# Splitting the feed-forward weight rounding on GpSimd in two, and moving the last tile's quantise and output chain to the Vector engine

A Trainium2 kernel in raw Bass, reviewed for correctness before it was run.

## The reference

~~~python
import numpy as np
import jax
import jax.numpy as jnp
def _softmax(x, axis=-1):
    return jax.nn.softmax(x, axis=axis)
def _gelu(x):
    return jax.nn.gelu(x, approximate=True)
def _silu(x):
    return jax.nn.silu(x)
def _sigmoid(x):
    return jax.nn.sigmoid(x)
def _layernorm(x, axis=-1, eps=1e-05):
    m = jnp.mean(x, axis=axis, keepdims=True)
    v = jnp.var(x, axis=axis, keepdims=True)
    return (x - m) / jnp.sqrt(v + eps)
def _scatter_add(tgt, idx, src, axis=0):
    return tgt.at[idx].add(src)
def _segment_sum(src, seg, n):
    return jax.ops.segment_sum(src, seg, n)
kernel_name = 'mk_flamingo_gated_d1_seqx_r4_157ac0'
def setup_inputs(seed: int=0):
    np.random.seed(seed)
    _w = jnp.asarray
    def _rec_inputs():
        import jax
        import jax.numpy as jnp
        _rk = jax.random.key(seed)
        x = -0.000125 + 0.9999 * jax.random.normal(jax.random.fold_in(_rk, 1), (32, 128, 512), jnp.float32)
        _lenS = 128 - jax.random.randint(jax.random.fold_in(_rk, 7), (32,), 0, max(1, 128 // 4) + 1, jnp.int32)
        _lenS2 = 128 - jax.random.randint(jax.random.fold_in(_rk, 8), (32,), 0, max(1, 128 // 4) + 1, jnp.int32)
        _ctx_2048P = jax.random.normal(jax.random.fold_in(_rk, 11), (32, 16, 512), jnp.float32)
        _ctx_2048c = jax.random.dirichlet(jax.random.fold_in(_rk, 511), 0.3 * jnp.ones((16,), jnp.float32), (32, 128))
        _ctx_2048t = jnp.einsum('bsk,bkd->bsd', _ctx_2048c, _ctx_2048P)
        _ctx_2048t = _ctx_2048t * jax.lax.rsqrt(jnp.mean(jnp.square(_ctx_2048t)) + 1e-12) * 0.953939
        ctx_2048 = -1.52775e-05 + 0.999936 * (_ctx_2048t + 0.3 * jax.random.normal(jax.random.fold_in(_rk, 611), (32, 128, 512), jnp.float32))
        _g = jax.random.normal(jax.random.fold_in(_rk, 9001), (2, 1), jnp.float32)
        _g = jnp.sign(_g) * jnp.maximum(jnp.abs(_g), 1.0) + (_g == 0) * 1.0
        g_xattn = _g[0]
        g_ffn = _g[1]
        return (x, ctx_2048, g_xattn, g_ffn)
    x, ctx_2048, g_xattn, g_ffn = _rec_inputs()
    def _L0_xattn_setup():
        import jax, jax.numpy as jnp
        import numpy as np
        B, S, D, H = (4, 1024, 512, 16)
        HD = D // H
        key = jax.random.key(seed)
        ks = jax.random.split(key, 12)
        sc = 1.0 / np.sqrt(D)
        inp = {'q': jax.random.normal(ks[0], (B, S, D), jnp.float32), 'k': jax.random.normal(ks[1], (B, S, D), jnp.float32), 'v': jax.random.normal(ks[2], (B, S, D), jnp.float32), 'Wq': jax.random.normal(ks[3], (D, D), jnp.float32) * sc, 'bq': jnp.zeros((D,), jnp.float32), 'Wk': jax.random.normal(ks[4], (D, D), jnp.float32) * sc, 'bk': jnp.zeros((D,), jnp.float32), 'Wv': jax.random.normal(ks[5], (D, D), jnp.float32) * sc, 'bv': jnp.zeros((D,), jnp.float32), 'Wo': jax.random.normal(ks[6], (D, D), jnp.float32) * sc, 'bo': jnp.zeros((D,), jnp.float32)}
        return inp
    _L0_xattn_all = _L0_xattn_setup()
    _L0_xattn_in = {k: v for k, v in _L0_xattn_all.items() if k in ('Wq', 'bq', 'Wk', 'bk', 'Wv', 'bv', 'Wo', 'bo')}
    del _L0_xattn_all
    def _L0_ffn_setup():
        import jax, jax.numpy as jnp
        import numpy as np
        BLOCK = 16
        F8_MAX = 448.0
        F4_MAX = 6.0
        def round_e2m1(x):
            s = jnp.sign(x)
            a = jnp.clip(jnp.abs(x), 0.0, F4_MAX)
            r_lo = jnp.round(a * 2.0) * 0.5
            r_mid = jnp.round(a)
            r_hi = jnp.round(a * 0.5) * 2.0
            return s * jnp.where(a < 2.0, r_lo, jnp.where(a < 4.0, r_mid, r_hi))
        def quantize_nvfp4(x, tensor_scale=None):
            M, K = x.shape
            if tensor_scale is None:
                tensor_scale = jnp.abs(x).max() / (F8_MAX * F4_MAX)
            xb = x.reshape(M, K // BLOCK, BLOCK)
            block_amax = jnp.abs(xb).max(axis=-1)
            bs = block_amax / (F4_MAX * tensor_scale)
            bs_q = jnp.clip(bs, 0.0, F8_MAX).astype(jnp.float8_e4m3fn).astype(jnp.float32)
            denom = jnp.where(bs_q == 0.0, 1.0, bs_q) * tensor_scale
            xq = round_e2m1(xb / denom[..., None])
            return (xq, bs_q, tensor_scale)
        key = jax.random.key(seed)
        k1, k2, k3 = jax.random.split(key, 3)
        B, S, K, N = (4, 512, 512, 512)
        x = jax.random.normal(k1, (B, S, K), dtype=jnp.float32)
        weight = jax.random.normal(k2, (N, K), dtype=jnp.float32) * 0.02
        bias = jax.random.normal(k3, (N,), dtype=jnp.float32) * 0.01
        x_tensor_scale = jnp.float32(5.5 / (F8_MAX * F4_MAX))
        return {'x': x, 'weight': weight, 'bias': bias, 'x_tensor_scale': x_tensor_scale}
    _L0_ffn_all = _L0_ffn_setup()
    _L0_ffn_in = {k: v for k, v in _L0_ffn_all.items() if k in ('weight', 'bias', 'x_tensor_scale')}
    del _L0_ffn_all
    return {'x': x, 'ctx_2048': ctx_2048, 'g_xattn': g_xattn, 'g_ffn': g_ffn, 'L0_xattn_Wq': _L0_xattn_in['Wq'], 'L0_xattn_bq': _L0_xattn_in['bq'], 'L0_xattn_Wk': _L0_xattn_in['Wk'], 'L0_xattn_bk': _L0_xattn_in['bk'], 'L0_xattn_Wv': _L0_xattn_in['Wv'], 'L0_xattn_bv': _L0_xattn_in['bv'], 'L0_xattn_Wo': _L0_xattn_in['Wo'], 'L0_xattn_bo': _L0_xattn_in['bo'], 'L0_ffn_weight': _L0_ffn_in['weight'], 'L0_ffn_bias': _L0_ffn_in['bias'], 'L0_ffn_x_tensor_scale': _L0_ffn_in['x_tensor_scale']}
def reference(x, ctx_2048, g_xattn, g_ffn, L0_xattn_Wq, L0_xattn_bq, L0_xattn_Wk, L0_xattn_bk, L0_xattn_Wv, L0_xattn_bv, L0_xattn_Wo, L0_xattn_bo, L0_ffn_weight, L0_ffn_bias, L0_ffn_x_tensor_scale):
    import jax
    import jax.numpy as jnp
    def _L0_xattn_ref(q, k, v, Wq, bq, Wk, bk, Wv, bv, Wo, bo):
        import jax, jax.numpy as jnp
        import numpy as np
        B, S, D, H = (4, 1024, 512, 16)
        HD = D // H
        bs, sl, nf = q.shape
        Q = (q @ Wq.T + bq).reshape(bs, sl, H, HD)
        K = (k @ Wk.T + bk).reshape(bs, sl, H, HD)
        V = (v @ Wv.T + bv).reshape(bs, sl, H, HD)
        score = jnp.einsum('bshd,bsgd->bshg', Q, K)
        weight = jax.nn.softmax(score, axis=-1)
        attn = jnp.einsum('bshg,bsgd->bshd', weight, V).reshape(bs, sl, nf)
        return attn @ Wo.T + bo
    def _L0_ffn_ref(x, weight, bias, x_tensor_scale):
        import jax, jax.numpy as jnp
        import numpy as np
        BLOCK = 16
        F8_MAX = 448.0
        F4_MAX = 6.0
        def round_e2m1(x):
            s = jnp.sign(x)
            a = jnp.clip(jnp.abs(x), 0.0, F4_MAX)
            r_lo = jnp.round(a * 2.0) * 0.5
            r_mid = jnp.round(a)
            r_hi = jnp.round(a * 0.5) * 2.0
            return s * jnp.where(a < 2.0, r_lo, jnp.where(a < 4.0, r_mid, r_hi))
        def quantize_nvfp4(x, tensor_scale=None):
            M, K = x.shape
            if tensor_scale is None:
                tensor_scale = jnp.abs(x).max() / (F8_MAX * F4_MAX)
            xb = x.reshape(M, K // BLOCK, BLOCK)
            block_amax = jnp.abs(xb).max(axis=-1)
            bs = block_amax / (F4_MAX * tensor_scale)
            bs_q = jnp.clip(bs, 0.0, F8_MAX).astype(jnp.float8_e4m3fn).astype(jnp.float32)
            denom = jnp.where(bs_q == 0.0, 1.0, bs_q) * tensor_scale
            xq = round_e2m1(xb / denom[..., None])
            return (xq, bs_q, tensor_scale)
        wq, ws, w_tensor_scale = quantize_nvfp4(weight)
        output_scale = x_tensor_scale * w_tensor_scale
        x2d = x.reshape(-1, x.shape[-1])
        xq, xs, _ = quantize_nvfp4(x2d, x_tensor_scale)
        xdq = xq * xs[..., None]
        wdq = wq * ws[..., None]
        out = jnp.einsum('mbk,nbk->mn', xdq, wdq) * output_scale + bias
        return out.reshape(*x.shape[:-1], out.shape[-1])
    x = x + jnp.tanh(g_xattn[0]) * _L0_xattn_ref(_layernorm(x, axis=-1), ctx_2048, ctx_2048, L0_xattn_Wq, L0_xattn_bq, L0_xattn_Wk, L0_xattn_bk, L0_xattn_Wv, L0_xattn_bv, L0_xattn_Wo, L0_xattn_bo)
    x = x + jnp.tanh(g_ffn[0]) * _L0_ffn_ref(_layernorm(x, axis=-1), L0_ffn_weight, L0_ffn_bias, L0_ffn_x_tensor_scale)
    return x
_drawn_inputs = setup_inputs
def setup_inputs(seed=0):
    import zlib
    import numpy as np
    out = dict(_drawn_inputs(seed))
    spreads = {'L0_xattn_bq': (0.0, 0.1),
     'L0_xattn_bk': (0.0, 0.1),
     'L0_xattn_bv': (0.0, 0.1),
     'L0_xattn_bo': (0.0, 0.1)}
    factors = {'L0_ffn_bias': 7.656}
    for name, (base, spread) in spreads.items():
        noise = np.random.default_rng([zlib.crc32(name.encode()), seed]).standard_normal(out[name].shape)
        drawn = base * np.exp(spread * noise) if base else spread * noise
        out[name] = jnp.asarray(drawn.astype(out[name].dtype))
    for name, factor in factors.items():
        out[name] = (out[name] * factor).astype(out[name].dtype)
    return out
~~~

## The kernel before

This version passed the check below.

Parts that the change does not touch are left out, as marked.

~~~python
from contextlib import ExitStack
import concourse.bass as bass
from concourse import mybir
F32 = mybir.dt.float32
F32R = mybir.dt.float32r
BF16 = mybir.dt.bfloat16
I32 = mybir.dt.int32
ALU = mybir.AluOpType
ACT = mybir.ActivationFunctionType
AX_X = mybir.AxisListType.X
UNROLL = 4
EPS = 1e-5
EXPONENT = 0x7F800000
F8_MAX, F4_MAX = 448.0, 6.0
MASKED = -1e30
class Tile:
    def __init__(self, n, k):
        self.n, self.k = n, k
    def __sub__(self, d):
        return Tile(self.n, self.k - d)
    def __add__(self, d):
        return Tile(self.n, self.k + d)
# ... lines 23 to 29 left out
def build(nc, x, ctx_in, g_xattn, g_ffn, Wq, bq, Wk, bk, Wv, bv, Wo, bo, Wf, bf, x_scale, out):
    NT, P, D = x.shape
    H, HD = 16, 32
    KC = D // P
    QD = 32
    NQ = P // QD
    NPI = 4
    PAIR = 2 * H
    BLK = 16
    NB = D // BLK
    LAST = NT + 2
    LOOP0 = 6
    LOOPS = (NT - 2 - LOOP0) // UNROLL
    LOOP1 = LOOP0 + UNROLL * LOOPS
    LN, QS = 5, 8
# ... lines 45 to 50 left out
    with ExitStack() as stack:
        def sb(name, shape, dt=F32):
            return stack.enter_context(nc.sbuf_tensor(name, shape, dt))
        def sem(name):
            return stack.enter_context(nc.semaphore(name))
# ... lines 56 to 80 left out
        QA = sb("QA", [P, 2, D])
        KA = sb("KA", [P, D])
        KBD = sb("KBD", [P, NQ, D])
        vN = sb("vN", [P, 2, D])
        v_dram = nc.dram_tensor("v_scratch", [2, P, D], F32, kind="Internal").ap()
        VV = sb("VV", [P, 2, D])
# ... lines 87 to 89 left out
        PT = sb("PT", [P, D])
        PBD = sb("PBD", [P, NQ, D])
# ... lines 92 to 118 left out
        banks = [stack.enter_context(nc.psum_tensor(f"bank{b}", [P, D], F32)) for b in range(8)]
        b_Wo, b_cT, b_Q, b_K, b_V, b_S, b_PV, b_oT = banks
        b_xT, b_F = b_oT, b_K
        WF_BANK = [b_K, b_Wo]
        b_dT = b_cT[:, 0:D // 2].bitcast(BF16)
        W_BANK = [0, 1, 2, 3, 4, 5, 6, 0, 5, 6, 0, 5, 0, 6, 0, 6]
# ... lines 125 to 129 left out
        v_in = [sem("v_in0"), sem("v_in1")]
        stored = [sem("stored0"), sem("stored1")]
        small_in, bq_in, bk_in, gbo_in, bv_in, gbf_in = sem("small_in"), sem("bq_in"), sem("bk_in"), sem("gbo_in"), sem("bv_in"), sem("gbf_in")
        w_in, wz = [sem(f"w_in{i}") for i in range(5)], sem("wz")
        set_pool, set_dve, set_act, set_pe = sem("set_pool"), sem("set_dve"), sem("set_act"), sem("set_pe")
        set_hi, set_lo, wq_dve, wq_pool = sem("set_hi"), sem("set_lo"), sem("wq_dve"), sem("wq_pool")
        set_wf, kbd_zero, pbd_zero = sem("set_wf"), sem("kbd_zero"), sem("pbd_zero")
        ln1_dve, ln1_ag, ln1_pow, xhat_ok, xb_ok = sem("ln1_dve"), sem("ln1_ag"), sem("ln1_pow"), sem("xhat_ok"), sem("xb_ok")
# ... lines 138 to 143 left out
        PV_mm, oN_ok, oT_mm, oT_hi, oT_lo = sem("PV_mm"), sem("oN_ok"), sem("oT_mm"), sem("oT_hi"), sem("oT_lo")
        Wo_mm, x1_ok, x1b_ok = sem("Wo_mm"), sem("x1_ok"), sem("x1b_ok")
        ln2_ag, ln2_std = sem("ln2_ag"), sem("ln2_std")
        ln2_dve, ln2_pow, xh2_ok, blk_ok = sem("ln2_dve"), sem("ln2_pow"), sem("xh2_ok"), sem("blk_ok")
        y_ok, ex_ok, cq_ok, sq_ok, rq_ok = sem("y_ok"), sem("ex_ok"), sem("cq_ok"), sem("sq_ok"), sem("rq_ok")
        xdq_ok, dT_mm, xdT_ok, F_mm = sem("xdq_ok"), sem("dT_mm"), sem("xdT_ok"), sem("F_mm")
        fs_ok, out_ok = sem("fs_ok"), sem("out_ok")
        def blocks(ap):
            return ap.rearrange("p (b k) -> p b k", k=BLK)
        def per_block(ap, nb=NB):
            return ap.unsqueeze(2).to_broadcast([P, nb, BLK])
        def groups(ap):
# ... lines 156 to 175 left out
        def _(sp):
            def load_w(i, w):
                sp.dma_start(wraw[i][:, :, :], w.rearrange("(a p) k -> p a k", p=P)).then_inc(w_in[i], 16)
            def dram_row(t):
                return t.index() if t.n is None else sp.snap(t.index())
            def load_x(t):
                src = x[dram_row(t), :, :]
# ... lines 183 to 206 left out
            def step(s):
# ... lines 208 to 214 left out
                if valid(t):
                    slot = t.k % 2
                    wait(sp, v_in[slot], t - 2, 16, 2)
                    sp.wait_ge(vN_ok, t.done())
                    sp.dma_start(v_dram[slot], vN[:, slot, :]).then_inc(v_out[slot], 16)
                    sp.wait_ge(v_out[slot], t.done(16, 2))
                    sp.dma_start(VV[:, slot, :].rearrange("p (q d) -> p q d", d=HD),
                                 v_dram[slot].rearrange("(q m) (g d) -> (m g) q d", m=2 * NQ, g=H))\
                        .then_inc(v_in[slot], 16)
                t = s - 3
                if valid(t):
                    dst = out[dram_row(t), :, :]
                    sp.wait_ge(out_ok, t.done())
                    sp.dma_start(dst, obuf[:, t.k % 2, :]).then_inc(stored[t.k % 2], 16)
            def drain():
                for s in range(NT, NT + 3):
                    step(Tile(None, s))
            steps(sp, step, drain)
            for slot in range(2):
                sp.wait_ge(stored[slot], 16 * (NT // 2))
        @block.gpsimd
        def _(pool):
# ... lines 237 to 246 left out
            def residual(t):
                wait(pool, x1_ok, t - 4)
                if t.n is None and t.k == 0:
                    pool.wait_ge(set_dve, 2)
                pool.tensor_tensor(xb[:, t.k % 4, :], xin[:, t.k % 2, :], gbo[:, :], ALU.add).then_inc(xb_ok, 1)
            def wait_normalise(t):
                pool.wait_ge(ln1_dve, t.done(LN))
                wait(pool, xT_mm, t - 2)
            def normalise(t):
                pool.tensor_scalar(xhat[:, t.k % 2, :], xin[:, t.k % 2, :], ln1[:, 11:12], ln1[:, 12:13],
                                   ALU.add, ALU.mult).then_inc(xhat_ok, 1)
            def round_y(t):
                pool.wait_ge(sq_ok, t.done())
                wait(pool, xdq_ok, t - 1)
                pool.tensor_tensor(rq[:, :], sq[:, :], cq[:, :], ALU.subtract).then_inc(rq_ok, 1)
            def normalise_P(t):
                pool.wait_ge(rec_ok, t.done())
                wait(pool, PT_ok, t - 1)
                pool.tensor_tensor(groups(pn[:, :]), groups(pe_[:, :]), per_group(srec[:, :]),
                                   ALU.mult).then_inc(pn_ok, 1)
            def bias_K(t):
                if t.n is None and t.k == 0:
                    pool.wait_ge(bias_ok, 2)
                pool.wait_ge(KA_ok, t.done())
                pool.tensor_tensor(KA[:, :], KA[:, :], bkA[:, :], ALU.add).then_inc(Kb_ok, 1)
            def ln2_start(t):
                first_rsqrt(t, ln2, ln2_dve, ln2_pow)
                wait(pool, out_ok, t - 2)
                if t.n is None and t.k == 0:
                    pool.wait_ge(set_dve, 3)
                pool.tensor_tensor(x1b[:, t.k % 2, :], x1[:, :], gbf[:, :], ALU.add).then_inc(x1b_ok, 1)
            def bias_Q(t):
                pool.wait_ge(QA_ok, t.done())
                pool.tensor_tensor(QA[:, t.k % 2, :], QA[:, t.k % 2, :], bqA[:, :], ALU.add).then_inc(Qb_ok, 1)
            def bias_V(t):
                pool.wait_ge(vraw_ok, t.done())
                if t.n is None and t.k == 0:
                    pool.wait_ge(bv_in, 16)
                pool.tensor_tensor(vN[:, t.k % 2, :], vN[:, t.k % 2, :], bvB[:, :], ALU.add).then_inc(vN_ok, 1)
            def over_scale(t):
                pool.wait_ge(blk_ok, t.done(QS))
                wait(pool, sq_ok, t - 1)
                pool.tensor_tensor(blocks(yq[:, :]), blocks(xh2[:, :]), per_block(blk[:, 7, :]),
                                   ALU.mult).then_inc(y_ok, 1)
            def output(t):
                pool.wait_ge(fs_ok, t.done())
                wait(pool, stored[t.k % 2], t - 2, 16, 2)
                pool.tensor_tensor(obuf[:, t.k % 2, :], fs[:, :], x1b[:, t.k % 2, :], ALU.add)\
                    .then_inc(out_ok, 1)
            def step(s):
                t = s + 1
                if valid(t):
                    first_rsqrt(t, ln1, ln1_dve, ln1_pow)
                    wait_normalise(t)
                if valid(s - 3):
                    round_y(s - 3)
                t = s + 1
                if valid(t):
                    normalise(t)
                    residual(t)
                if s.n is None and s.k == 0:
                    pool.wait_ge(set_pe, 3 * KC)
                    pool.memset(KBD[:, :, :], 0.0).then_inc(kbd_zero, 1)
                if s.n is None and s.k == 2:
                    pool.wait_ge(wq_dve, 4)
                    pool.tensor_tensor(wy, wy, wf, ALU.subtract).then_inc(wq_pool, 1)
                if valid(s - 1):
                    normalise_P(s - 1)
                if valid(s):
                    bias_K(s)
                if s.n is None and s.k == 1:
                    pool.wait_ge(wq_dve, 3)
                    pool.tensor_tensor(blocks(wy), blocks(wf), per_block(wb(7), KC * NB), ALU.mult)\
                        .then_inc(wq_pool, 1)
                if valid(s - 2):
                    ln2_start(s - 2)
                if valid(s):
                    bias_Q(s)
                    bias_V(s)
                if valid(s - 2):
                    over_scale(s - 2)
                if valid(s - 3):
                    output(s - 3)
            def drain():
                last = Tile(None, NT - 1)
                normalise_P(last)
                round_y(last - 2)
                ln2_start(last - 1)
                over_scale(last - 1)
                output(last - 2)
                ln2_start(last)
                round_y(last - 1)
                over_scale(last)
                output(last - 1)
                round_y(last)
                output(last)
            def behind_step0():
                pool.wait_ge(set_pe, 4 * KC)
                pool.memset(PBD[:, :, :], 0.0).then_inc(pbd_zero, 1)
                pool.wait_ge(wq_dve, 2)
                pool.partition_all_reduce(wst[:, 1:2], wst[:, 0:1], P, bass.bass_isa.ReduceOp.max)\
                    .then_inc(wq_pool, 1)
            first_rsqrt(T0, ln1, ln1_dve, ln1_pow)
            wait_normalise(T0)
            normalise(T0)
            residual(T0)
            steps(pool, step, drain, [behind_step0])
        @block.scalar
        def _(act):
            for dst, src in ((g2[:, 0:1], g_xattn), (g2[:, 1:2], g_ffn)):
                act.dma_start(dst, src.unsqueeze(0).to_broadcast([P, 1])).then_inc(small_in, 16)
            act.dma_start(ts[:, :], x_scale.to_broadcast([P, 1])).then_inc(small_in, 16)
            def high(i):
                for k in range(KC):
                    m = KC * i + k
                    act.wait_ge(set_pe, m + 1)
                    act.activation(WTh[i][:, k, :], banks[W_BANK[m]][:, :], ACT.Copy).then_inc(set_hi, 1)
            def high_x(t):
                act.wait_ge(xT_mm, t.done())
                wait(act, Q_mm, t - 1)
                act.activation(xTh[:, :], b_xT[:, :], ACT.Copy).then_inc(xT_hi, 1)
            def high_ctx(t):
                act.wait_ge(cT_mm, t.done())
                wait(act, V_mm, t - 1)
                act.activation(cTh[:, :], b_cT[:, :], ACT.Copy).then_inc(cT_hi, 1)
            def weight_f():
                for part, bank in enumerate(WF_BANK):
                    act.wait_ge(set_pe, 4 * KC + part + 1)
                    act.activation(WfT[:, 2 * part:2 * part + 2, :].rearrange("p a n -> p (a n)"),
                                   bank[:, :].bitcast(BF16), ACT.Copy).then_inc(set_wf, 1)
            def high_o(t):
# ... lines 378 to 384 left out
            def dequantised_T(t):
                act.wait_ge(dT_mm, t.done())
                wait(act, F_mm, t - 1)
                act.activation(xdT[:, :], b_dT, ACT.Copy).then_inc(xdT_ok, 1)
            def block_P(t):
                act.wait_ge(PT_ok, t.done())
                wait(act, PV_mm, t - 1)
                if t.n is None and t.k == 0:
                    act.wait_ge(pbd_zero, 1)
                for c in range(NQ):
                    q = slice(QD * c, QD * c + QD)
                    last = act.activation(PBD[q, c, :], PT[q, :], ACT.Copy)
                last.then_inc(PBD_ok, 1)
            def normalise2(t):
                act.wait_ge(ln2_std, t.done())
                wait(act, y_ok, t - 1)
                act.activation(xh2[:, :], x1[:, :], ACT.Identity, bias=ln2[:, 11:12],
                               scale=ln2[:, 12:13]).then_inc(xh2_ok, 1)
            def V_out(t):
                act.wait_ge(V_mm, t.done())
                wait(act, v_out[t.k % 2], t - 2, 16, 2)
                act.activation(vN[:, t.k % 2, :], b_V[:, :], ACT.Copy).then_inc(vraw_ok, 1)
            def scale_F(t):
                act.wait_ge(F_mm, t.done())
                wait(act, out_ok, t - 1)
                act.activation(fs[:, :], b_F[:, :], ACT.Copy, scale=oscale[:, :]).then_inc(fs_ok, 1)
            def last_tile(t):
                return t.n is None and t.k == NT - 1
            def block_K(t, j0, j1):
                if j0 == 0:
                    act.wait_ge(Kb_ok, t.done())
                    wait(act, S_mm, t - 1)
                    if t.n is None and t.k == 0:
                        act.wait_ge(kbd_zero, 1)
                for j in range(j0, j1):
                    q = slice(QD * j, QD * j + QD)
                    copy = act.activation(KBD[q, j, :], KA[q, :], ACT.Copy)
                if j1 == NQ:
                    copy.then_inc(KBD_ok, 1)
            def step(s):
# ... lines 425 to 430 left out
                if valid(s + 1):
                    high_x(s + 1)
                if s.n is None and s.k == 0:
                    high(3)
                if s.n is None and s.k == 3:
                    weight_f()
                if valid(s - 1):
                    block_P(s - 1)
                if valid(s - 2):
                    normalise2(s - 2)
                if valid(s):
                    block_K(s, 0, NQ if last_tile(s) else 1)
                if valid(s + 1):
                    high_ctx(s + 1)
                if valid(s):
                    V_out(s)
                if valid(s - 3):
                    scale_F(s - 3)
                if valid(s) and not last_tile(s):
                    block_K(s, 1, NQ)
            def drain():
                last = Tile(None, NT - 1)
                high_o(last - 1)
                exponential(last)
                block_P(last)
                normalise2(last - 1)
                dequantised_T(last - 2)
                high_o(last)
                scale_F(last - 2)
                normalise2(last)
                dequantised_T(last - 1)
                scale_F(last - 1)
                dequantised_T(last)
                scale_F(last)
            high_x(T0)
            high(0)
            act.wait_ge(small_in, 16 * 3)
            act.activation(tg[:, :], g2[:, :], ACT.Tanh).then_inc(set_act, 1)
            high(1)
            high_ctx(T0)
            high(2)
            steps(act, step, drain)
        @block.vector
        def _(dve):
            made = [0]
            def chain(ins):
                made[0] += 1
                ins.then_inc(wz, 1)
                dve.wait_ge(wz, made[0])
            def link(ins, signal, t, each, j):
                ins.then_inc(signal, 1)
                dve.wait_ge(signal, t.link(each, j))
            dve.memset(maskA[:, :], 0.0)
            chain(dve.memset(maskB[:, :], 0.0))
            for row, r in ((0, 0), (QD, 1)):
                dve.memset(maskA[row:row + 1, :].rearrange("p (c r h) -> p c r h", r=2, h=H)[:, :, r, :], 1.0)
                last = dve.memset(maskB[row:row + 1, :].rearrange("p (b r g) -> p b r g", r=2, g=H)[:, :, 1 - r, :],
                                  MASKED)
            last.then_inc(set_dve, 1)
            def biases():
                for raw, dst, landed in ((pe_, bqA, bq_in), (pn, bkA, bk_in)):
                    dve.wait_ge(landed, 16)
                    dve.transpose(by_token(dst[:, :]), by_head(raw[:, :])).then_inc(bias_ok, 1)
            def gated(bias_rows, landed, gate):
                dve.wait_ge(landed, 16)
                dve.wait_ge(set_act, 1)
                dve.tensor_scalar(bias_rows[:, :], bias_rows[:, :], gate, None, ALU.mult).then_inc(set_dve, 1)
            def low(i):
                for k in range(KC):
                    m = KC * i + k
                    dve.wait_ge(set_hi, m + 1)
                    dve.tensor_tensor(WTl[i][:, k, :], banks[W_BANK[m]][:, :], WTh[i][:, k, :].bitcast(F32),
                                      ALU.subtract).then_inc(set_lo, 1)
            def weight_max():
                dve.wait_ge(w_in[4], 16)
                chain(dve.tensor_reduce(wb(0), blocks(wf), AX_X, ALU.max, apply_absolute_value=True))
                dve.tensor_reduce(wst[:, 0:1], wb(0), AX_X, ALU.max).then_inc(wq_dve, 2)
            def weight_scales():
                dve.wait_ge(wq_pool, 1)
                chain(dve.tensor_scalar(wst[:, 2:3], wst[:, 1:2], 1.0 / (F8_MAX * F4_MAX), None, ALU.mult))
                chain(dve.tensor_scalar(wst[:, 3:4], wst[:, 2:3], F4_MAX, None, ALU.mult))
                chain(dve.reciprocal(wst[:, 4:5], wst[:, 3:4]))
                chain(dve.tensor_scalar(k6[:, 1:2], ts[:, :], F4_MAX, None, ALU.mult))
                dve.reciprocal(k6[:, 0:1], k6[:, 1:2])
                chain(dve.tensor_tensor(wst[:, 5:6], wst[:, 2:3], ts[:, :], ALU.mult))
                chain(dve.tensor_tensor(oscale[:, :], wst[:, 5:6], tg[:, 1:2], ALU.mult))
                chain(dve.tensor_scalar(wb(1), wb(0), wst[:, 4:5], F8_MAX, ALU.mult, ALU.min))
                chain(dve.tensor_scalar(wb(2).bitcast(I32), wb(1).bitcast(I32), EXPONENT, None, ALU.bitwise_and))
                chain(dve.tensor_scalar(wb(3), wb(2), 2.0 ** -6, 1.5 * 2.0 ** 20, ALU.max, ALU.mult))
                chain(dve.tensor_tensor(wb(4), wb(1), wb(3), ALU.add))
                chain(dve.tensor_tensor(wb(5), wb(4), wb(3), ALU.subtract))
                chain(dve.tensor_scalar(wb(6), wb(5), 2.0 ** -9, wst[:, 2:3], ALU.max, ALU.mult))
                dve.reciprocal(wb(7), wb(6)).then_inc(wq_dve, 1)
            def weight_values():
                dve.wait_ge(wq_pool, 2)
                chain(dve.tensor_scalar(wf.bitcast(I32), wy.bitcast(I32), EXPONENT, None, ALU.bitwise_and))
                chain(dve.tensor_scalar(wf, wf, 1.0, 1.5 * 2.0 ** 22, ALU.max, ALU.mult))
                dve.scalar_tensor_tensor(out=wy, in0=wy, scalar=-F4_MAX, in1=wf, op0=ALU.max, op1=ALU.add)\
                    .then_inc(wq_dve, 1)
            def weight_values_out():
                dve.wait_ge(wq_pool, 3)
                dve.scalar_tensor_tensor(out=blocks(wdq), in0=blocks(wy), scalar=F4_MAX, in1=per_block(wb(5), KC * NB),
                                         op0=ALU.min, op1=ALU.mult).then_inc(wq_dve, 1)
            def aggregate(t, w, links, ag):
                dve.wait_ge(links, t.link(LN, 1))
                dve.memset(w[:, 14:15], 0.0)
                dve.bn_aggr(w[:, 6:8], w[:, 0:6]).then_inc(ag, 1)
            def variance(t, w, links, ag):
                dve.wait_ge(ag, t.done())
                dve.tensor_scalar(w[:, 8:9], w[:, 7:8], EPS, None, ALU.add).then_inc(links, 1)
            def newton(t, w, links, power, mean):
                dve.wait_ge(power, t.done())
                dve.scalar_tensor_tensor(out=w[:, 10:11], in0=w[:, 9:10], scalar=w[:, 8:9], in1=w[:, 9:10],
                                         op0=ALU.mult, op1=ALU.mult).then_inc(links, 1)
                mean()
                dve.wait_ge(links, t.link(LN, 3))
                link(dve.tensor_scalar(w[:, 13:14], w[:, 10:11], -0.5, 1.5, ALU.mult, ALU.add), links, t, LN, 4)
                dve.tensor_tensor(w[:, 12:13], w[:, 9:10], w[:, 13:14], ALU.mult).then_inc(links, 1)
            def b(i):
                return blk[:, i, :]
            def ln1_stats(t):
                dve.wait_ge(x_in[t.k % 2], t.done(16, 2))
                wait(dve, xhat_ok, t - 1)
                dve.bn_stats(ln1[:, 0:6], xin[:, t.k % 2, :]).then_inc(ln1_dve, 1)
            def ln1_aggregate(t):
                aggregate(t, ln1, ln1_dve, ln1_ag)
            def ln1_variance(t):
                variance(t, ln1, ln1_dve, ln1_ag)
            def ln1_scale(t):
                newton(t, ln1, ln1_dve, ln1_pow,
                       lambda: dve.tensor_scalar(ln1[:, 11:12], ln1[:, 6:7], -1.0, None, ALU.mult))
            def low_ctx(t):
                dve.wait_ge(cT_hi, t.done())
                dve.tensor_tensor(cTl[:, :], b_cT[:, :], cTh[:, :].bitcast(F32), ALU.subtract).then_inc(cT_lo, 1)
            def low_x(t):
                dve.wait_ge(xT_hi, t.done())
                wait(dve, Q_mm, t - 1)
                dve.tensor_tensor(xTl[:, :], b_xT[:, :], xTh[:, :].bitcast(F32), ALU.subtract).then_inc(xT_lo, 1)
            def heads_T(t):
                dve.wait_ge(PV_mm, t.done())
                wait(dve, oT_mm, t - 1)
                dve.transpose(by_head(oN[:, :]), by_token(b_PV[:, :])).then_inc(oN_ok, 1)
            def exponent(t):
                dve.wait_ge(y_ok, t.done())
                wait(dve, rq_ok, t - 1)
                dve.tensor_scalar(ex[:, :].bitcast(I32), yq[:, :].bitcast(I32), EXPONENT, None,
                                  ALU.bitwise_and).then_inc(ex_ok, 1)
            def rounding(t):
                dve.wait_ge(ex_ok, t.done())
                dve.tensor_scalar(cq[:, :], ex[:, :], 1.0, 1.5 * 2.0 ** 22, ALU.max, ALU.mult).then_inc(cq_ok, 1)
            def add_rounding(t):
                dve.wait_ge(cq_ok, t.done())
                dve.scalar_tensor_tensor(out=sq[:, :], in0=yq[:, :], scalar=-F4_MAX, in1=cq[:, :],
                                         op0=ALU.max, op1=ALU.add).then_inc(sq_ok, 1)
            def low_o(t):
                dve.wait_ge(oT_hi, t.done())
                wait(dve, Wo_mm, t - 1)
                dve.tensor_tensor(oTl[:, :], b_oT[:, :], oTh[:, :].bitcast(F32), ALU.subtract).then_inc(oT_lo, 1)
            def scores_max(t):
                dve.wait_ge(S_mm, t.done())
# ... lines 591 to 593 left out
                dve.tensor_tensor(groups(sx[:, :]), groups(b_S[:, :]), per_group(smax[:, :]),
                                  ALU.subtract).then_inc(sx_ok, 1)
            def dequantise(t):
                dve.wait_ge(rq_ok, t.done())
                wait(dve, dT_mm, t - 1)
                dve.scalar_tensor_tensor(out=blocks(xdq[:, :]), in0=blocks(rq[:, :]), scalar=F4_MAX,
                                         in1=per_block(blk[:, 5, :]), op0=ALU.min, op1=ALU.mult)\
                    .then_inc(xdq_ok, 1)
            def exp_sum(t):
                dve.wait_ge(exp_ok, t.done())
                dve.tensor_reduce(ssum[:, :], groups(pe_[:, :]), AX_X, ALU.add).then_inc(sum_ok, 1)
                dve.wait_ge(sum_ok, t.done())
                wait(dve, pn_ok, t - 1)
# ... lines 607 to 611 left out
            def attended(t):
                dve.wait_ge(Wo_mm, t.done())
                dve.wait_ge(xb_ok, t.done())
                wait(dve, xh2_ok, t - 1)
                wait(dve, x1b_ok, t - 1)
                dve.scalar_tensor_tensor(out=x1[:, :], in0=b_Wo[:, :], scalar=tg[:, 0:1], in1=xb[:, t.k % 4, :],
                                         op0=ALU.mult, op1=ALU.add).then_inc(x1_ok, 1)
            def P_T(t):
                dve.wait_ge(pn_ok, t.done())
# ... lines 621 to 627 left out
            def ln2_scale(t):
                newton(t, ln2, ln2_dve, ln2_pow,
                       lambda: dve.scalar_tensor_tensor(out=ln2[:, 15:16], in0=ln2[:, 6:7], scalar=-1.0,
                                                        in1=ln2[:, 9:10], op0=ALU.mult, op1=ALU.mult))
                dve.tensor_tensor(ln2[:, 11:12], ln2[:, 15:16], ln2[:, 13:14], ALU.mult).then_inc(ln2_std, 1)
            def Q_T(t):
                dve.wait_ge(Q_mm, t.done())
                wait(dve, S_mm, t - 2)
                dve.transpose(by_token(QA[:, t.k % 2, :]), by_head(b_Q[:, :])).then_inc(QA_ok, 1)
            def block_max(t):
                dve.wait_ge(xh2_ok, t.done())
                dve.tensor_reduce(b(0), blocks(xh2[:, :]), AX_X, ALU.max, apply_absolute_value=True)\
                    .then_inc(blk_ok, 1)
            def block_scales(t):
                dve.wait_ge(blk_ok, t.link(QS, 1))
                link(dve.tensor_scalar(b(1), b(0), k6[:, 0:1], F8_MAX, ALU.mult, ALU.min), blk_ok, t, QS, 2)
                link(dve.tensor_scalar(b(2).bitcast(I32), b(1).bitcast(I32), EXPONENT, None, ALU.bitwise_and),
                     blk_ok, t, QS, 3)
                link(dve.tensor_scalar(b(3), b(2), 2.0 ** -6, 1.5 * 2.0 ** 20, ALU.max, ALU.mult),
                     blk_ok, t, QS, 4)
                link(dve.tensor_tensor(b(4), b(1), b(3), ALU.add), blk_ok, t, QS, 5)
                link(dve.tensor_tensor(b(5), b(4), b(3), ALU.subtract), blk_ok, t, QS, 6)
                link(dve.tensor_scalar(b(6), b(5), 2.0 ** -9, ts[:, :], ALU.max, ALU.mult), blk_ok, t, QS, 7)
                wait(dve, y_ok, t - 1)
                dve.reciprocal(b(7), b(6)).then_inc(blk_ok, 1)
            def step(s):
                if valid(s - 2):
# ... lines 655 to 667 left out
                if valid(s + 1):
                    ln1_scale(s + 1)
                if s.n is None and s.k == 0:
                    low(2)
                if valid(s - 2):
                    low_o(s - 2)
                if valid(s - 1):
                    scores_max(s - 1)
                if s.n is None and s.k == 1:
                    weight_scales()
                if valid(s - 3):
# ... lines 679 to 689 left out
                if valid(s + 1):
                    low_x(s + 1)
                if s.n is None and s.k == 0:
                    low(3)
                    biases()
# ... lines 695 to 698 left out
                if valid(s - 2):
                    block_max(s - 2)
                if valid(s + 1):
                    low_ctx(s + 1)
                if valid(s - 2):
                    block_scales(s - 2)
            def drain():
                last = Tile(None, NT - 1)
                heads_T(last - 1)
                scores_max(last)
                low_o(last - 1)
                exp_sum(last)
                exponent(last - 2)
                rounding(last - 2)
                add_rounding(last - 2)
                P_T(last)
                attended(last - 1)
                ln2_variance(last - 1)
                dequantise(last - 2)
                ln2_scale(last - 1)
                heads_T(last)
                block_max(last - 1)
                low_o(last)
                block_scales(last - 1)
                attended(last)
                ln2_variance(last)
                exponent(last - 1)
                rounding(last - 1)
                add_rounding(last - 1)
                ln2_scale(last)
                dequantise(last - 1)
                block_max(last)
                block_scales(last)
                exponent(last)
                rounding(last)
                add_rounding(last)
                dequantise(last)
            ln1_stats(T0)
            ln1_aggregate(T0)
            ln1_variance(T0)
            ln1_scale(T0)
            low_x(T0)
            low(0)
            low(1)
            low_ctx(T0)
            gated(gbo, gbo_in, tg[:, 0:1])
            def behind_step0():
                gated(gbf, gbf_in, tg[:, 1:2])
                weight_max()
            steps(dve, step, drain, [behind_step0, weight_values, weight_values_out])
        @block.tensor
        def _(pe):
            def weight(i):
                pe.wait_ge(w_in[i], 16)
                for k in range(KC):
                    m = KC * i + k
                    if bank_free(m):
                        pe.wait_ge(set_lo, bank_free(m))
                    for a in range(KC):
                        last = pe.transpose(banks[W_BANK[m]][:, P * a:P * a + P], wraw[i][:, a, P * k:P * k + P],
                                            ident[:, :])
                    last.then_inc(set_pe, 1)
            def weight_f():
                rows = wdq.rearrange("p (a k) -> p a k", a=KC)
                pe.wait_ge(wq_dve, 5)
                for part, bank in enumerate(WF_BANK):
                    if part == 0:
                        pe.wait_ge(KA_ok, 4)
                    else:
                        pe.wait_ge(x1_ok, 2)
                    for k in range(2):
                        for a in range(KC):
                            at, row = D * k + P * a, P * (2 * part + k)
                            last = pe.transpose(bank[:, :].bitcast(BF16)[:, at:at + P], rows[:, a, row:row + P],
                                                ident16[:, :])
# ... lines 774 to 801 left out
            def project_Q(t):
                if t.n is None and t.k == 0:
                    pe.wait_ge(set_lo, KC)
                pe.wait_ge(xT_lo, t.done())
                wait(pe, QA_ok, t - 1)
                project(b_Q, xTh, xTl, 0, Q_mm)
            def scores(t):
# ... lines 809 to 816 left out
                for pair in range(NPI * NQ):
                    pi, c = pair // NQ, pair % NQ
                    cols = slice(PAIR * pair, PAIR * pair + PAIR)
                    last = pe.matmul(b_S[QD * c:QD * c + QD, P * pi:P * pi + P], QA[:, t.k % 2, cols],
                                     KBD[:, :, cols], start=False, stop=(pair == NPI * NQ - 1),
# ... lines 822 to 832 left out
            def project_K(t):
                if t.n is None and t.k == 0:
                    weight(2)
                    pe.wait_ge(set_lo, 2 * KC)
# ... lines 837 to 842 left out
            def project_o(t):
                pe.wait_ge(oT_lo, t.done())
                if t.n is None and t.k == 0:
                    pe.wait_ge(set_lo, 4 * KC)
                elif t.n is None and t.k == 2:
                    pe.wait_ge(set_wf, 2)
                else:
# ... lines 850 to 860 left out
            def project_V(t):
                if t.n is None and t.k == 0:
                    pe.wait_ge(set_lo, 3 * KC)
                wait(pe, vraw_ok, t - 1)
                project(b_V, cTh, cTl, 2, V_mm)
            def feed_forward(t):
                pe.wait_ge(xdT_ok, t.done())
                if t.n is None and t.k == 0:
                    pe.wait_ge(set_wf, 2)
                if valid(t + 3):
# ... lines 871 to 873 left out
                for k in range(KC):
                    last = pe.matmul(b_F[:, :], xdT[:, P * k:P * k + P], WfT[:, k, :], start=(k == 0),
                                     stop=(k == KC - 1))
                last.then_inc(F_mm, 1)
            def attend(t):
                pe.wait_ge(PBD_ok, t.done())
# ... lines 880 to 891 left out
            def step(s):
# ... lines 893 to 904 left out
                if valid(s + 1):
                    transpose_x(s + 1)
                if s.n is None and s.k == 0:
                    weight(3)
                if s.n is None and s.k == 3:
# ... lines 910 to 938 left out
_INS = ["x", "ctx_2048", "g_xattn", "g_ffn", "L0_xattn_Wq", "L0_xattn_bq", "L0_xattn_Wk", "L0_xattn_bk",
        "L0_xattn_Wv", "L0_xattn_bv", "L0_xattn_Wo", "L0_xattn_bo", "L0_ffn_weight", "L0_ffn_bias",
        "L0_ffn_x_tensor_scale"]
def kernel(**inputs):
# ... lines 943 to 948 left out
    for name in _INS:
# ... lines 950 to 953 left out
        args.append(nc.dram_tensor(f"in_{name}", a.shape, _mybir.dt.from_np(a.dtype), kind="ExternalInput").ap())
    shape = arrays["in_x"].shape
    args.append(nc.dram_tensor("out", shape, _mybir.dt.from_np(_np.dtype("float32")), kind="ExternalOutput").ap())
# ... lines 957 to 960 left out
~~~

## The change

The change shortens two latency-critical stretches. The one-time weight rounding subtract on GpSimd is cut into two halves, so that `normalise_P` and `bias_K` of step 2 run between them instead of behind one long instruction. In the drain, the last tile's over-scale, rounding subtract, output scaling and residual add move to the Vector engine. This saves the engine hops, and one `scalar_tensor_tensor` that reads the matmul result straight from PSUM replaces the ScalarE and GpSimd pair.

~~~diff
--- before.py
+++ after.py
@@ -292,8 +292,11 @@
                 pool.wait_ge(fs_ok, t.done())
                 wait(pool, stored[t.k % 2], t - 2, 16, 2)
                 pool.tensor_tensor(obuf[:, t.k % 2, :], fs[:, :], x1b[:, t.k % 2, :], ALU.add)\
                     .then_inc(out_ok, 1)
+            def round_weight(part):
+                half_w = slice(part * (KC // 2) * D, (part + 1) * (KC // 2) * D)
+                pool.tensor_tensor(wy[:, half_w], wy[:, half_w], wf[:, half_w], ALU.subtract).then_inc(wq_pool, 1)
             def step(s):
                 t = s + 1
                 if valid(t):
                     first_rsqrt(t, ln1, ln1_dve, ln1_pow)
@@ -308,13 +311,15 @@
                     pool.wait_ge(set_pe, 3 * KC)
                     pool.memset(KBD[:, :, :], 0.0).then_inc(kbd_zero, 1)
                 if s.n is None and s.k == 2:
                     pool.wait_ge(wq_dve, 4)
-                    pool.tensor_tensor(wy, wy, wf, ALU.subtract).then_inc(wq_pool, 1)
+                    round_weight(0)
                 if valid(s - 1):
                     normalise_P(s - 1)
                 if valid(s):
                     bias_K(s)
+                if s.n is None and s.k == 2:
+                    round_weight(1)
                 if s.n is None and s.k == 1:
                     pool.wait_ge(wq_dve, 3)
                     pool.tensor_tensor(blocks(wy), blocks(wf), per_block(wb(7), KC * NB), ALU.mult)\
                         .then_inc(wq_pool, 1)
@@ -335,12 +340,9 @@
                 over_scale(last - 1)
                 output(last - 2)
                 ln2_start(last)
                 round_y(last - 1)
-                over_scale(last)
                 output(last - 1)
-                round_y(last)
-                output(last)
             def behind_step0():
                 pool.wait_ge(set_pe, 4 * KC)
                 pool.memset(PBD[:, :, :], 0.0).then_inc(pbd_zero, 1)
                 pool.wait_ge(wq_dve, 2)
@@ -460,9 +462,8 @@
                 normalise2(last)
                 dequantised_T(last - 1)
                 scale_F(last - 1)
                 dequantised_T(last)
-                scale_F(last)
             high_x(T0)
             high(0)
             act.wait_ge(small_in, 16 * 3)
             act.activation(tg[:, :], g2[:, :], ACT.Tanh).then_inc(set_act, 1)
@@ -527,9 +528,9 @@
                 chain(dve.tensor_scalar(wf, wf, 1.0, 1.5 * 2.0 ** 22, ALU.max, ALU.mult))
                 dve.scalar_tensor_tensor(out=wy, in0=wy, scalar=-F4_MAX, in1=wf, op0=ALU.max, op1=ALU.add)\
                     .then_inc(wq_dve, 1)
             def weight_values_out():
-                dve.wait_ge(wq_pool, 3)
+                dve.wait_ge(wq_pool, 4)
                 dve.scalar_tensor_tensor(out=blocks(wdq), in0=blocks(wy), scalar=F4_MAX, in1=per_block(wb(5), KC * NB),
                                          op0=ALU.min, op1=ALU.mult).then_inc(wq_dve, 1)
             def aggregate(t, w, links, ag):
                 dve.wait_ge(links, t.link(LN, 1))
@@ -728,12 +729,23 @@
                 ln2_scale(last)
                 dequantise(last - 1)
                 block_max(last)
                 block_scales(last)
+                dve.wait_ge(blk_ok, last.done(QS))
+                dve.tensor_tensor(blocks(yq[:, :]), blocks(xh2[:, :]), per_block(blk[:, 7, :]),
+                                  ALU.mult).then_inc(y_ok, 1)
                 exponent(last)
                 rounding(last)
                 add_rounding(last)
+                dve.wait_ge(sq_ok, last.done())
+                dve.tensor_tensor(rq[:, :], sq[:, :], cq[:, :], ALU.subtract).then_inc(rq_ok, 1)
                 dequantise(last)
+                slot = last.k % 2
+                dve.wait_ge(F_mm, last.done())
+                dve.wait_ge(x1b_ok, last.done())
+                dve.wait_ge(stored[slot], (last - 2).done(16, 2))
+                dve.scalar_tensor_tensor(out=obuf[:, slot, :], in0=b_F[:, :], scalar=oscale[:, :],
+                                         in1=x1b[:, slot, :], op0=ALU.mult, op1=ALU.add).then_inc(out_ok, 1)
             ln1_stats(T0)
             ln1_aggregate(T0)
             ln1_variance(T0)
             ln1_scale(T0)
~~~

## The check

The check is the build for the chip, then a run in the instruction-level simulator with its race detector on. The run must end, and the outputs must be finite and agree with the reference within bounds. The ways it can end:

A. it passes
B. a data race: two accesses to the same memory (SBUF, PSUM or DRAM) that nothing orders, a PSUM bank conflict among them
C. a semaphore race: a wait that different increments can meet, or an increment or clear that is not ordered with a wait and can change what the wait sees
D. deadlock or hang: instructions wait on each other for ever, whether the build finds the cycle, the simulator stops, or the run times out
E. NaN or inf turns up in an output or on the way
F. wrong values: finite, but they differ from the reference by more than the check allows
G. a read of memory that was never written or still holds another tile's data, or an access out of bounds
H. the build refuses the kernel: no space, an operand or instruction that the hardware rules do not allow, or a check of the builder such as low-precision accumulation
I. the chip stops the program with an error

## The review, before the run

**Weight rounding.** `wq_pool` now counts all-reduce 1, scaling 2, half 0 gives 3, half 1 gives 4. `weight_values` waits for 2 and `weight_values_out` for 4, which is right. With KC = 4 and D = 512 the slices are 0:1024 and 1024:2048, which cover `wy`. Half 1 sits behind `bias_K(2)`, which needs `KA_ok` of tile 2. The Vector engine signals that inside step 2, before its `weight_values_out` hook, so no cycle forms.

**yq on the Vector engine.** `blk_ok` reaches 8 per tile and `dve.wait_ge(blk_ok, last.done(QS))` covers `b(7)`. `xh2` was awaited in `block_max(last)`. GpSimd's `wait(pool, sq_ok, t - 1)` is gone. However, `dequantise(last - 1)` waited for `rq_ok` of tile 30, which follows `sq_ok` of tile 30, so the old readers of `yq` are finished. `exponent(last)` waits on `y_ok`, so the read-after-write is covered. The Trainium skill's "VectorE: DVE Perf Modes" says program order alone does not give that.

**y_ok with two incrementers.** GpSimd makes 31 increments and the Vector engine the 32nd. `block_scales(last)` waits for `y_ok` of tile 30 first, so they are ordered. ACT's wait in `normalise2(last)` precedes `xh2_ok` of tile 31, so the new increment cannot meet it.

**rq and rq_ok.** `dequantise(last - 1)` waits for `rq_ok` 31 before the Vector engine adds the 32nd. Its read of `rq` precedes the new write on the same engine, with `blk_ok` links between. That is the pattern already used for `b(5)`. `sq` and `cq` are awaited.

**Final instruction operands.** `b_F` is ordered by `F_mm`; `x1b` by `x1b_ok`; `oscale` by the `wz` chain. Slot 1 of `obuf` is free after `stored[1]` reaches 240, the store of tile 29. One PSUM input and a pointer scalar is the form `attended` already uses. ACT no longer reads the bank for tile 31. Its read for tile 30 precedes `dequantised_T(last)` in ACT order, and the visible chain to `F_mm` 32 runs through that. The algebra is unchanged: F·oscale + x1b.

**out_ok, the least trusted place.** GpSimd increments it for tiles 0..30, and the Vector engine now adds one for tile 31. SP uses the count for both: `sp.wait_ge(out_ok, t.done())` is ≥31 before it stores `obuf` slot 0 (tile 30), then ≥32 for slot 1.

For the ≥31 wait to mean tile 30, the Vector engine's increment must follow GpSimd's `output(last - 1)`. None of its waits gives that:
- `x1b_ok` 32 comes from `ln2_start(last)`, which GpSimd issues before `round_y(last - 1)` and `output(last - 1)`.
- `rq_ok` 31 also comes from before `output(last - 1)`.
- `stored[1]` at 240 implies only `out_ok` 30.
- `F_mm` 32 follows ACT's `scale_F(last - 1)`, hence `fs_ok` 31. That is the input of `output(last - 1)`, not its completion.

The old order ran through `scale_F(last)`, whose `wait(act, out_ok, t - 1)` held ACT until tile 30 was out, and through GpSimd's program order. Both were removed.

With `out_ok` at 30 from GpSimd, the Vector engine can raise it to 31 while `output(30)` is pending. SP would then store slot 0 before or while GpSimd writes it. Typical timing probably favours GpSimd, because tile 31 still has a transpose, an ACT copy and four matmuls to go. Timing is not an ordering, though, and a detector that asks which increments can satisfy a wait should object. A separate semaphore for the last output, or a Vector-engine wait for `out_ok` 31 before the instruction, would close it.

**Hang.** SP, ACT and GpSimd all progress without the removed calls. No visible wait needs `fs_ok` 32.

Chances: A 0.13, B 0.09, C 0.70, D 0.03, E 0.01, F 0.02, G 0.01, H 0.01, I 0.00

Forecast: C

## The result

The version failed with a semaphore race.

~~~text
SemaphoreRace: DVE (I-2509) increments semaphore 188:out_ok from 31 to 32 and is not ordered after SP (I-273)'s wait for it >= 31, which can be met by Pool (I-691) (incremented it to 31) and also by this update: on hardware the wait may pass after either.
~~~

## The repair

A later version passed the same check. Against the failing version:

~~~diff
--- before.py
+++ after.py
@@ -141,19 +141,19 @@
         QA_ok, KA_ok, Qb_ok, Kb_ok, KBD_ok, vN_ok, vraw_ok, bias_ok = sem("QA_ok"), sem("KA_ok"), sem("Qb_ok"), sem("Kb_ok"), sem("KBD_ok"), sem("vN_ok"), sem("vraw_ok"), sem("bias_ok")
         S_mm, max_ok, sx_ok, exp_ok = sem("S_mm"), sem("max_ok"), sem("sx_ok"), sem("exp_ok")
         sum_ok, rec_ok, pn_ok, PT_ok, PBD_ok = sem("sum_ok"), sem("rec_ok"), sem("pn_ok"), sem("PT_ok"), sem("PBD_ok")
         PV_mm, oN_ok, oT_mm, oT_hi, oT_lo = sem("PV_mm"), sem("oN_ok"), sem("oT_mm"), sem("oT_hi"), sem("oT_lo")
         Wo_mm, x1_ok, x1b_ok = sem("Wo_mm"), sem("x1_ok"), sem("x1b_ok")
         ln2_ag, ln2_std = sem("ln2_ag"), sem("ln2_std")
         ln2_dve, ln2_pow, xh2_ok, blk_ok = sem("ln2_dve"), sem("ln2_pow"), sem("xh2_ok"), sem("blk_ok")
         y_ok, ex_ok, cq_ok, sq_ok, rq_ok = sem("y_ok"), sem("ex_ok"), sem("cq_ok"), sem("sq_ok"), sem("rq_ok")
         xdq_ok, dT_mm, xdT_ok, F_mm = sem("xdq_ok"), sem("dT_mm"), sem("xdT_ok"), sem("F_mm")
-        fs_ok, out_ok = sem("fs_ok"), sem("out_ok")
+        fs_ok, out_ok, last_out = sem("fs_ok"), sem("out_ok"), sem("last_out")
         def blocks(ap):
             return ap.rearrange("p (b k) -> p b k", k=BLK)
         def per_block(ap, nb=NB):
             return ap.unsqueeze(2).to_broadcast([P, nb, BLK])
         def groups(ap):
             return ap.rearrange("p (b g) -> p b g", g=PAIR)
         def per_group(ap):
             return ap.unsqueeze(2).to_broadcast([P, H, PAIR])
         def by_head(ap):
@@ -218,19 +218,22 @@
                     sp.wait_ge(vN_ok, t.done())
                     sp.dma_start(v_dram[slot], vN[:, slot, :]).then_inc(v_out[slot], 16)
                     sp.wait_ge(v_out[slot], t.done(16, 2))
                     sp.dma_start(VV[:, slot, :].rearrange("p (q d) -> p q d", d=HD),
                                  v_dram[slot].rearrange("(q m) (g d) -> (m g) q d", m=2 * NQ, g=H))\
                         .then_inc(v_in[slot], 16)
                 t = s - 3
                 if valid(t):
                     dst = out[dram_row(t), :, :]
-                    sp.wait_ge(out_ok, t.done())
+                    if t.n is None and t.k == NT - 1:
+                        sp.wait_ge(last_out, 1)
+                    else:
+                        sp.wait_ge(out_ok, t.done())
                     sp.dma_start(dst, obuf[:, t.k % 2, :]).then_inc(stored[t.k % 2], 16)
             def drain():
                 for s in range(NT, NT + 3):
                     step(Tile(None, s))
             steps(sp, step, drain)
             for slot in range(2):
                 sp.wait_ge(stored[slot], 16 * (NT // 2))
         @block.gpsimd
         def _(pool):
@@ -738,19 +741,19 @@
                 add_rounding(last)
                 dve.wait_ge(sq_ok, last.done())
                 dve.tensor_tensor(rq[:, :], sq[:, :], cq[:, :], ALU.subtract).then_inc(rq_ok, 1)
                 dequantise(last)
                 slot = last.k % 2
                 dve.wait_ge(F_mm, last.done())
                 dve.wait_ge(x1b_ok, last.done())
                 dve.wait_ge(stored[slot], (last - 2).done(16, 2))
                 dve.scalar_tensor_tensor(out=obuf[:, slot, :], in0=b_F[:, :], scalar=oscale[:, :],
-                                         in1=x1b[:, slot, :], op0=ALU.mult, op1=ALU.add).then_inc(out_ok, 1)
+                                         in1=x1b[:, slot, :], op0=ALU.mult, op1=ALU.add).then_inc(last_out, 1)
             ln1_stats(T0)
             ln1_aggregate(T0)
             ln1_variance(T0)
             ln1_scale(T0)
             low_x(T0)
             low(0)
             low(1)
             low_ctx(T0)
             gated(gbo, gbo_in, tg[:, 0:1])
~~~

## Which parts matter

Each of these was run through the same check:

- only the part of the repair at lines 150 to 150 (from `fs_ok, out_ok = sem("fs_ok"), sem("out_ok")`) of the failing version: failed with a semaphore race, as before
- the repair without its part at lines 227 to 227 (from `sp.wait_ge(out_ok, t.done())`) of the failing version: deadlocked ("DeadlockException: Deadlock detected! / simulate(): machine quiescent with 5 timeline(s) still parked — deadlock: /   core 0 I-275: parked on SemWait { wait: SyncWait { sync_type: semaphore, id: 188, ant_name: Some("out_ok"), wait_mode: sem_ge_imm, wait_value: Some(32), wait_reg: None }, receive_overhead_ns: 0 }")
- the repair without its part at lines 747 to 747 (from `in1=x1b[:, slot, :], op0=ALU.mult, op1=ALU.add).then_inc(out_ok, 1)`) of the failing version: failed with a semaphore race, as before

## Why

`out_ok` counts finished outputs in `obuf`. SP reads the count with `sp.wait_ge(out_ok, t.done())` before it stores each tile. With 32 tiles, tile 30 (slot 0) is stored after `out_ok` >= 31 and tile 31 (slot 1) after >= 32.

Before the change every increment came from GpSimd's `output(t)`. One engine's in-order increments made the count name the tile: 31 could only mean that tile 30 was out.

The change removed `output(last)` from GpSimd's drain and let the Vector engine produce tile 31. That instruction ends in `in1=x1b[:, slot, :], op0=ALU.mult, op1=ALU.add).then_inc(out_ok, 1)`. GpSimd now supplies 31 increments and the Vector engine one more.

Nothing shown holds the Vector engine's increment back until SP has passed its wait for 31, or until GpSimd has finished tile 30:
- `dve.wait_ge(x1b_ok, last.done())` is met by `ln2_start(last)`, which GpSimd issues before `output(last - 1)`.
- `dve.wait_ge(stored[slot], (last - 2).done(16, 2))` concerns slot 1 and tile 29. It proves that SP passed its wait for 30, not its wait for 31.
- `dve.wait_ge(F_mm, last.done())` reaches back through `dequantised_T(last)` to `scale_F(last - 1)`. That gives `fs_ok` for tile 30, the input of `output(last - 1)`, not its end.

The removed `scale_F(last)` used to hold ACT with `wait(act, out_ok, t - 1)`. That order is gone too.

In the simulated run GpSimd came first: the message says Pool incremented `out_ok` to 31 and DVE moved it from 31 to 32. The detector objects because nothing orders the Vector engine's increment after SP's wait or after GpSimd's increment to 31, so the other order was open. With `out_ok` at 30, the Vector engine's increment would also meet SP's wait for 31.

The repair gives the last tile its own semaphore, `last_out`, incremented only by the Vector engine. SP waits for `last_out` >= 1 on tile 31 and for `out_ok` on all others. Each count now has a single producer, so 31 means tile 30 again. This cures the order and does not merely quiet the check.

The runs of parts show that the edits at lines 227 and 747 are needed together; that both need the declaration follows from the code:
- The declaration alone leaves the race.
- Without line 747 the Vector engine still increments `out_ok`, so the same kind of failure returns. By the code SP would also wait for a `last_out` that never comes, but no run shows that.
- Without line 227 the run deadlocks. The waiter is SP's wait for tile 31, the last in its drain. The step it depends on is the Vector engine's final instruction, which now signals `last_out`. `out_ok` stops at 31, and one timeline is parked on `out_ok` with wait value 32. That this is SP's wait follows from the code: no other visible wait on `out_ok` reaches 32.

The split weight rounding and the `wq_pool` wait of 4 have nothing to do with the fault. `y_ok` and `rq_ok` also gained a second incrementer. They stayed unchanged in the version that passed.

The runs do not settle whether wrong data was ever stored in simulation. They also do not settle whether a Vector-engine wait for `out_ok` >= 31 would satisfy the detector (not run).

## On a chip

It could do harm: the tool says that on hardware the wait may pass after either increment, and by the code SP could then store `obuf` slot 0 while it still held tile 28's output or a half-written tile 30, giving wrong values with nothing in the code to raise an error. This needs the Vector engine to finish tile 31 before GpSimd finishes `output(last - 1)`, and in the simulated run GpSimd came first. No chip run is shown.

## The review in hindsight

The forecast was right. The deciding step was to ask what value 31 of `out_ok` meant once two engines fed it, and then to go through the waits in front of the Vector engine's last instruction that might order it. The line "That is the input of `output(last - 1)`, not its completion" closed the one path that looked like an order. The review also noted that GpSimd would probably win and still refused to count timing as order, which matches the message.

One point stays open, in the suggested cures. The review said that a Vector-engine wait for `out_ok` 31 "would close it". Such a wait orders the increment after GpSimd's, which protects the data. The tool's complaint names two things: the increment "is not ordered after SP (I-273)'s wait", which would still be so, and that wait can be met "also by this update", which would no longer be so. Whether the detector accepts it is not run. The review's other suggestion, a separate semaphore, is what the repair does.

## What to carry to other kernels

When one iteration's work moves to another engine, look at every semaphore it signals and ask whether each waited value still names one event. Where a counter is fed by two engines, check that the second engine's increment cannot meet a wait meant for the first engine's, and whether it is ordered after that wait, which is what the tool asked here; waits for the inputs of the other engine's pending work do not show either. In this kernel a separate semaphore for the moved iteration restored the meaning, but producer and waiter had to change together: moving only one of them left the race or deadlocked.
